# A change to a kernel

A Trainium2 kernel in raw Bass. Each change is traced through the code before it is run; then its result is given, and at the end why.

## The inputs

From the reference program:

~~~python
kernel_name = 'mk_cond_seq_d4_seqx_r8_38a781'
~~~

The reference program's inputs, by name, type and shape:

~~~text
x: float32 [32, 128, 144]
cond_1152: float32 [32, 144]
L0_cond_w_adaln: float32 [144, 864]
L0_cond_b_adaln: float32 [864]
L0_cond_w_qkv: float32 [144, 432]
L0_cond_b_qkv: float32 [432]
L0_cond_w_proj: float32 [144, 144]
L0_cond_b_proj: float32 [144]
L0_cond_w_gate: float32 [144, 4]
L0_cond_w1: float32 [4, 144, 576]
L0_cond_b1: float32 [4, 576]
L0_cond_w2: float32 [4, 576, 144]
L0_cond_b2: float32 [4, 144]
L1_cond_W_qkv: float32 [144, 432]
L1_cond_b_qkv: float32 [432]
L1_cond_W_proj: float32 [144, 144]
L1_cond_b_proj: float32 [144]
L1_cond_W_fc1: float32 [144, 576]
L1_cond_b_fc1: float32 [576]
L1_cond_W_fc2: float32 [576, 144]
L1_cond_b_fc2: float32 [144]
L1_cond_W_ada: float32 [144, 864]
L1_cond_b_ada: float32 [864]
L2_cond_g1: float32 [1]
L2_cond_g2: float32 [1]
L2_cond_qkv_w: float32 [432, 144]
L2_cond_qkv_b: float32 [432]
L2_cond_qg: float32 [1]
L2_cond_kg: float32 [1]
L2_cond_proj_w: float32 [144, 144]
L2_cond_proj_b: float32 [144]
L2_cond_fc1_w: float32 [576, 144]
L2_cond_fc1_b: float32 [576]
L2_cond_fc2_w: float32 [144, 576]
L2_cond_fc2_b: float32 [144]
L2_cond_ada_w: float32 [864, 144]
L2_cond_ada_b: float32 [864]
L3_cond_qkv_w: float32 [144, 432]
L3_cond_qkv_b: float32 [432]
L3_cond_proj_w: float32 [144, 144]
L3_cond_proj_b: float32 [144]
L3_cond_fc1_w: float32 [144, 576]
L3_cond_fc1_b: float32 [576]
L3_cond_fc2_w: float32 [576, 144]
L3_cond_fc2_b: float32 [144]
L3_cond_ada_w: float32 [144, 864]
L3_cond_ada_b: float32 [864]
~~~

## The kernel

This version passes the check below. Parts that the changes do not touch are left out, as marked.

~~~python
import math
from contextlib import ExitStack
from functools import partial
import concourse.bass as bass
from concourse import mybir
F32 = mybir.dt.float32
F32R = mybir.dt.float32r
BF16 = mybir.dt.bfloat16
I32 = mybir.dt.int32
ALU = mybir.AluOpType
ACT = mybir.ActivationFunctionType
AX = mybir.AxisListType
B, T, C = 32, 128, 144
H, D = 16, 9
HID = 576
E = 4
L = 4
G = 4
NG = B // G
TG = G * T
CM = 128
CR_CH = C - CM
REM = 4 * CR_CH + 2
QK_ROWS = 96
QK_DIMS = QK_ROWS // H
KS = 6 * D
TB = T // H
TOK_V = [96, 48]
MASK = -1e30
KT = HID // 128 + 1
TAIL = HID - 128 * (KT - 1)
PAD = 128 - TAIL
VS = D + 1
VW = H * VS + 32
CR = 64
# ... lines 36 to 42 stand in the diff
def norm_order():
    order = [0, 1, 2]
    for l in range(L):
# ... lines 46 to 60 left out
    more = l < L - 1
# ... lines 62 to 73 left out
def slot_of(k):
    l, which, g = k // 16, k % 16 // 8, k % 8
    if which == 0 and g < 3:
        return g if l == 0 else 2
    return g % 2
def build(nc, io):
    ctx = ExitStack()
    with ctx:
        def sb(name, shape, dt=F32):
            return ctx.enter_context(nc.sbuf_tensor(name, shape, dt))
        def sem(name):
            return ctx.enter_context(nc.semaphore(name))
# ... lines 86 to 89 left out
        masks = sb("masks", [128, 2])
# ... lines 91 to 97 left out
        wfc1_t = sb("wfc1", [CM, E * HID + PAD])
        wfc1 = wfc1_t[:, 0:E * HID].rearrange("p (e n) -> p e n", e=E)
        wfc2 = sb("wfc2", [128, E, KT, C])
        wgate = sb("wgate", [CM, E])
        rqkv = sb("rqkv", [REM, L, 3 * C], F32R)
        rproj = sb("rproj", [REM, L, C], F32R)
        rfc1_t = sb("rfc1", [REM, E * HID + PAD], F32R)
        rfc1 = rfc1_t[:, 0:E * HID].rearrange("p (e n) -> p e n", e=E)
# ... lines 106 to 114 left out
        hT = sb("hT", [CM, 3, TG])
        hmod = sb("hmod", [REM - 2, TG])
        hhi = sb("hhi", [REM - 2, TG], F32R)
        hr = sb("hr", [REM, 3, TG], F32R)
# ... lines 119 to 127 left out
        OT = sb("OT", [128, 2, 4, T])
# ... lines 129 to 135 left out
        hid = sb("hid", [128, KT, TG])
        acc = On
# ... lines 138 to 165 left out
        mods_r = qk_f[0:2 * B, at2 + L * 6 * C:at2 + L * 6 * C + 2 * (REM - 2)] \
            .rearrange("b (s k c) -> b s k c", s=2, c=CR_CH)
        NST = 3
        wtmp = hid_f[0:REM, NST * HID:NST * HID + HID].bitcast(F32R)
        stage = hid_f[0:REM, 0:NST * HID].rearrange("p (s n) -> p s n", s=NST)
        pairs = [ctx.enter_context(nc.psum_tensor(f"banks{2 * i}", [128, 2, 512], F32)) for i in range(4)]
        bank = [pairs[i // 2][:, i % 2, :] for i in range(8)]
# ... lines 173 to 176 left out
        q_si, q_id, q_c, q_w0 = sem("q_si"), sem("q_id"), sem("q_c"), sem("q_w0")
        q_wp = sem("q_wp")
        q_x, q_x4 = [sem(f"q_x{i}") for i in range(4)], sem("q_x4")
        q_ada = [sem(f"q_ada{l}") for l in range(L)]
        q_w1 = sem("q_w1")
# ... lines 182 to 187 stand in the diff
        q_vw, q_vr, q_mask = sem("q_vw"), sem("q_vr"), sem("q_mask")
        q_g = [sem("q_g0"), sem("q_g1")]
        s_ada, s_ht, s_hr, s_qk, s_qt = sem("s_ada"), sem("s_ht"), sem("s_hr"), sem("s_qk"), sem("s_qt")
        s_v, s_sm, s_mt, s_st, s_pv = sem("s_v"), sem("s_sm"), sem("s_mt"), sem("s_st"), sem("s_pv")
        s_otok, s_ont, s_onr, s_pj = sem("s_otok"), sem("s_ont"), sem("s_onr"), sem("s_pj")
        s_fc1, s_y, s_lg, s_vt = sem("s_fc1"), sem("s_y"), sem("s_lg"), sem("s_vt")
        a_si, a_gt, a_ht, a_p1, a_qt = sem("a_si"), sem("a_gt"), sem("a_ht"), sem("a_p1"), sem("a_qt")
        a_sq, a_exp, a_v, a_ot, a_ont = sem("a_sq"), sem("a_exp"), sem("a_v"), sem("a_ot"), sem("a_ont")
        a_gelu, a_ha, a_oa, a_vt = sem("a_gelu"), sem("a_ha"), sem("a_oa"), sem("a_vt")
        d_set, d_wa, d_ws, d_mod, d_stat = sem("d_set"), sem("d_wa"), sem("d_ws"), sem("d_mod"), sem("d_stat")
        d_mv, d_hm, d_hr, d_rep = sem("d_mv"), sem("d_hm"), sem("d_hr"), sem("d_rep")
        d_r1, d_sm, d_mt, d_rec = sem("d_r1"), sem("d_sm"), sem("d_mt"), sem("d_rec")
        d_on, d_onr, d_gate, d_ss = sem("d_on"), sem("d_onr"), sem("d_gate"), sem("d_ss")
        d_nw, d_qn, d_top, d_cw, d_y = sem("d_nw"), sem("d_qn"), sem("d_top"), sem("d_cw"), sem("d_y")
# ... lines 202 to 207 stand in the diff
        for l in range(1, L):
            chunks += [("qkv", l), ("proj", l)]
        NEAR = 2
        EARLY = len(chunks)
# ... lines 212 to 217 stand in the diff
            return i % NST if i < EARLY else i - EARLY
        def written(n):
            return 64 * (n + 1) if n < 24 else 64 * 24 + 192 * (n + 1 - 24)
        def fetched(n):
            return 144 * (n // 3 + 1)
        def normal(k):
# ... lines 224 to 230 stand in the diff
            rows = KS if l < 3 else KS + TB
            tile = qk[64 * s:64 * s + rows, side, n % 3]
            if l < 3:
                return tile[:, 4 * c + i, T * b:T * b + T]
            at = (G * c + b) * TG
            return tile.rearrange("r h t -> r (h t)")[:, at + i:at + TG:4]
        @block.sync
        def _(sp):
            def load_chunk(i, q=sp):
                what, k = chunks[i]
                n = WIDTH[what]
                done = q_st[i % NST] if i < EARLY else q_late[i - EARLY]
                if NST <= i < EARLY:
                    sp.wait_ge(d_ws, CR + i - NST + 1)
                src, bias = io.rest(what, k)
                q.dma_start(stage[0:4 * CR_CH, staged(i), 0:n], src.unsqueeze(0).to_broadcast([4, CR_CH, n])) \
                    .then_inc(done, 16)
                if bias is not None:
                    q.dma_start(stage[4 * CR_CH:REM, staged(i), 0:n], bias.unsqueeze(0).to_broadcast([2, n])) \
                        .then_inc(done, 16)
            def load_ada(l):
                sp.dma_start(ada[:, l, :], io.ada_w[l][0:CM, :]).then_inc(q_ada[l], 16)
                sp.dma_start(adar[0:CR_CH, l, :], io.ada_w[l][CM:C, :]).then_inc(q_ada[l], 16)
                sp.dma_start(adar[CR_CH:CR_CH + 1, l, :], io.ada_b[l].unsqueeze(0)).then_inc(q_ada[l], 16)
# ... lines 255 to 257 left out
            xv = io.x.rearrange("b t c -> t b c")
# ... lines 259 to 261 left out
            sp.dma_start(wqkv[:, 0, :], io.qkv_w[0][0:CM, :]).then_inc(q_w0, 16)
# ... lines 263 to 268 left out
            def load_first(k, done):
                sp.dma_start(wfc1[:, slot("fc1", k), :], io.mlp(k)[0][0:CM, :]).then_inc(done, 16)
            def load_second(k, done):
                _, w2, b2 = io.mlp(k)
                at = slot("fc1", k)
# ... lines 274 to 280 stand in the diff
                    load_first(k, q_w1)
                else:
                    load_second(k, q_w1)
                if g == 0:
                    sp.dma_start(wgate[:], io.gate_w[0:CM, :]).then_inc(q_w1, 16)
            def late_weights():
# ... lines 287 to 292 stand in the diff
                sp.dma_start(gbuf[:, i1 % 2, :, :].rearrange("t b c -> t (b c)"),
                             gate_scr[l, w, G * g:G * g + G, :].rearrange("b c -> (b c)").unsqueeze(0)
                             .to_broadcast([T, G * C])).then_inc(q_g[i1 % 2], 16)
            def write_parts(l, n):
# ... lines 297 to 300 left out
                for m in range(3):
# ... lines 302 to 304 left out
                    for side in range(2):
                        a = max(0, QK_DIMS * m - D * side)
                        b = min(D, QK_DIMS * (m + 1) - D * side)
                        if a >= b:
                            continue
                        r0 = H * (a + D * side) - QK_ROWS * m
                        src = parts[r0:r0 + H * (b - a), m]
                        if l < 3:
                            sp.dma_start(qk_scr[p, side, :, a:b].rearrange("a d h t -> (d h) a t"), src).then_inc(q_w, 16)
# ... lines 314 to 317 left out
            def read_parts(l, n):
# ... lines 319 to 328 left out
                for s in range(2):
                    r0 = 64 * s
                    for part in range(3):
                        rows = (3 - part) * D
# ... lines 333 to 361 left out
            def attention(l):
                n0, m0 = 8 * l, 16 * l
                if l == 0:
# ... lines 365 to 371 left out
                    load_gates(0)
# ... lines 373 to 380 left out
                for g in range(8):
# ... lines 382 to 386 left out
                    load_gates(m0 + g + 1)
                    if l == 0:
                        far_weights(g)
                    if l == 0 and 1 <= g <= 4:
                        for i in range(3 + 2 * g, 5 + 2 * g):
# ... lines 392 to 397 stand in the diff
                        load_second(l - 1, q_w2[l - 1])
            def mlp(l):
                m0, n = 16 * l + 8, 8 * l + 8
# ... lines 401 to 407 stand in the diff
                        sp.dma_start(wproj[:, g, :], io.proj_w[g][0:CM, :]).then_inc(q_wq[g - 1], 16)
                    if l < 3 and l != 1 and g in (4, 6):
                        write_parts(l + 1, n + (g - 4) // 2)
                        read_parts(l + 1, n + (g - 4) // 2)
                    if l == 1 and g == 6:
                        write_parts(l + 1, n)
# ... lines 414 to 419 stand in the diff
                            .then_inc(q_out, 16)
            for l in range(L):
                attention(l)
                mlp(l)
            sp.wait_ge(q_out, 16 * NG)
# ... lines 425 to 431 stand in the diff
                if l:
                    pe.wait_ge(d_ms, CR + l)
                    pe.wait_ge(a_gt, CR + l)
                for w in range(2):
                    out, cols = bank[7][B * w:B * w + B, 0:3 * C], slice(3 * C * w, 3 * C * w + 3 * C)
                    pe.matmul(out, si[:], ada[:, l, cols], start=True, stop=False)
                    mm = pe.matmul(out, sir[:], adar[:, l, cols], start=False, stop=True)
                mm.then_inc(s_ada, 1)
            def turn_mods(l):
# ... lines 441 to 445 left out
                for s in range(2):
                    mm = pe.transpose(bank[4][0:REM - 2, 2 * B * (s + 2):2 * B * (s + 3)],
                                      mods_r[:, s].rearrange("b k c -> b (k c)"), ident[0:2 * B, 0:2 * B])
                mm.then_inc(s_mod, 1)
            def t_main(k, o):
                i = NTH[k]
                pe.wait_ge(*normal(k))
                for b in range(G):
                    mm = pe.transpose(bank[o][:, T * b:T * b + T], xn[:, i % 2, b, 0:CM], ident[:])
                mm.then_inc(s_ht, 1)
            def t_rem(k, o):
                i = NTH[k]
                pe.wait_ge(g_xr, CR + i + 1)
                for b in range(G):
                    mm = pe.transpose(bank[o][0:REM - 2, T * b:T * b + T],
# ... lines 461 to 465 left out
            def q_and_k(l, n, m, o):
                out = bank[o][0:QK_ROWS, :]
                if l == 2:
                    pe.wait_ge(d_qn, CR + 8 * (n - 16) + (8 if m else 4))
                    qs, _ = by_token(n)
                    for b in range(G):
                        mm = pe.transpose(out[:, T * b:T * b + T], qs[:, b, QK_ROWS * m:QK_ROWS * m + QK_ROWS], ident[:])
# ... lines 473 to 482 left out
            def q_and_k_by_token(n, b, o):
                k = 32 + n % 8
                wait_normed(k)
                at = slice(T * b, T * b + T)
# ... lines 487 to 512 left out
            def scores_for_max(l, U):
# ... lines 514 to 518 left out
                for i in range(4):
                    for s in range(2):
                        mm = pe.matmul(bank[s][:, T * i:T * i + T], operand(l, 0, n, U, s, i),
# ... lines 522 to 528 left out
            def scores(l, U):
# ... lines 530 to 532 left out
                for i in range(4):
                    at = slice(T * i, T * i + T)
# ... lines 535 to 537 left out
                    for s in range(2):
                        half = slice(64 * s, 64 * s + 64)
                        mm = pe.matmul(bank[2 + s][:, at], pick[half, 4 * (u % 2) + i, :], mT[half, u // 2, :],
                                       start=False, stop=True)
                mm.then_inc(s_st, 1)
            def weigh(U):
# ... lines 544 to 546 left out
                for s in range(2):
                    for i in range(4):
                        h = 8 * s + 4 * (u % 2) + i
                        mm = pe.matmul(bank[4][32 * i:32 * i + 32, T * s:T * s + T],
                                       V[:, n % 3, u // 2, VS * h:VS * h + 32],
                                       prob[:, 2 * (U % 2) + s, T * i:T * i + T], start=True, stop=True)
                mm.then_inc(s_pv, 1)
            def to_tokens(nb):
                pe.wait_ge(a_ot, CR + 2 * nb + 2)
                for c in range(4):
                    mm = pe.transpose(bank[7][:, T * c:T * c + T], OT[:, nb % 2, c, :], ident[:])
                mm.then_inc(s_otok, 1)
            def on_main(n, o):
                pe.wait_ge(d_on, CR + 4 * (n + 1))
                for b in range(G):
                    mm = pe.transpose(bank[o][:, T * b:T * b + T], On[:, b, 0:CM], ident[:])
                mm.then_inc(s_ont, 1)
            def on_rem(n, o):
                pe.wait_ge(g_ox, CR + n + 1)
                for b in range(G):
                    mm = pe.transpose(bank[o][0:REM - 2, T * b:T * b + T], Onr[:, b].rearrange("t r c -> t (r c)"), ident[:])
                mm.then_inc(s_onr, 1)
            def project(l, n, q, o):
                if n == 0:
                    pe.wait_ge(q_wp, 16)
                    pe.wait_ge(d_ws, CR + NEAR)
                pe.wait_ge(a_ont, CR + n + 1)
                pe.wait_ge(d_onr, CR + n + 1)
                for b in (2 * q, 2 * q + 1):
                    out, at = bank[o][:, C * (b % 2):C * (b % 2) + C], slice(T * b, T * b + T)
                    pe.matmul(out, OnT[:, at], wproj[:, l, :], start=True, stop=False)
                    mm = pe.matmul(out, onr[:, at], rproj[:, l, :], start=False, stop=True)
# ... lines 579 to 586 stand in the diff
                scores(l, U0)
            def attention(l):
                n0, m0, last = 8 * l, 16 * l, 64 * l + 64
                if l == 0:
# ... lines 591 to 595 left out
                    pe.wait_ge(d_ws, CR + 1)
# ... lines 597 to 630 left out
                for g in range(8):
                    n, m = n0 + g, m0 + g
                    new = turned_at(l, g)
                    for u in range(UNITS):
                        U = UNITS * n + u
# ... lines 636 to 721 left out
            def by_token_unit(g, u, n, m, new):
# ... lines 723 to 734 left out
                if u == 5 and g < 6:
                    pe.wait_ge(d_r1, CR + 3 * (n + 2) + 3)
                    values(2, n + 2, 0, 6)
                    if g:
                        pe.wait_ge(d_gate, CR + 2 * m)
# ... lines 740 to 751 left out
            def mlp(l):
                m0, N = 16 * l + 8, 8 * l + 8
                M = 16 * l + 16
                if l == 0:
                    pe.wait_ge(q_w1, 16 * (1 + 4 * E))
                    pe.wait_ge(d_ws, CR + EARLY + 1)
                if l >= 1:
                    pe.wait_ge(q_w2[l - 1], 16 * 4)
                if l == 1:
                    pe.wait_ge(d_ws, CR + len(chunks) + 2)
                pe.wait_ge(a_exp, CR + 8 * N)
                def first(e, f0, h, tiles):
                    for t in tiles:
                        i, at = f0 + t, HID * fc1_slot(l, e) + 128 * t
                        pe.wait_ge(a_gelu, CR + i - 1)
# ... lines 767 to 772 stand in the diff
                        if g == 0 and e == 0:
                            pe.wait_ge(a_ot, CR + UNITS * N)
                            pe.wait_ge(d_gate, CR + 2 * m0 - 2)
                        elif l == 0:
                            pe.wait_ge(d_y, CR + Y_OF[0] * g + 2 * e + q - 1)
                        else:
                            pe.wait_ge(d_gate, CR + 2 * i1 + q - 1)
                    for t in range(KT):
                        if b == 0:
                            pe.wait_ge(a_gelu, CR + f0 + t + 1)
                        rows = 128 if t < KT - 1 else TAIL + 1
                        mm = pe.matmul(bank[4 + q][:, C * (b % 2):C * (b % 2) + C], hid[0:rows, t, T * b:T * b + T],
                                       wfc2[0:rows, k, t, :], start=(t == 0), stop=(t == KT - 1))
                    if b % 2:
                        mm.then_inc(s_y, 1)
                def gate_logits(g, h):
                    pe.wait_ge(d_top, CR + 2 * g)
                    if g == 0:
                        pe.wait_ge(d_sm, CR + 8 * N)
                    for b in range(G):
                        out, at = bank[0][:, E * b:E * b + E], slice(T * b, T * b + T)
                        pe.matmul(out, hT[:, h, at], wgate[:], start=True, stop=False)
                        mm = pe.matmul(out, hr[0:REM - 2, h, at], rgate[:], start=False, stop=True)
                    mm.then_inc(s_lg, 1)
# ... lines 797 to 820 left out
                def after_tile(g, t):
                    if g == 0 and t == 1:
                        pe.wait_ge(d_mt, CR + 4 * N)
                        pe.wait_ge(d_on, CR + 4 * N - 1)
                        to_tokens(4 * N - 1)
                    if g == 0 and t == 2:
                        pe.wait_ge(a_ht, CR + 4 * (NTH[m0 + 1] + 1))
                        on_main(N - 1, 6)
                    if g == 0 and t == 3:
                        on_rem(N - 1, 7)
                    if l < 3 and g in (5, 7) and t == 1:
                        n = N + (g - 5) // 2
                        if l == 1:
                            pe.wait_ge(a_qt, CR + 4 * (n - 16) + 3)
                            values(l + 1, n, 0, 7)
                            pe.wait_ge(a_qt, CR + 4 * (n - 16) + 4)
                            values(l + 1, n, 1, 6)
                        else:
                            make = values_by_dim if l == 2 else partial(values, l + 1)
                            pe.wait_ge(d_r1, CR + 3 * n + 2)
                            make(n, 0, 6)
                            pe.wait_ge(d_r1, CR + 3 * n + 3)
                            make(n, 1, 7)
                    if l == 2 and g == 7 and t == 3:
                        pe.wait_ge(a_vt, CR + 3)
                        values(3, N, 0, 6)
                        pe.wait_ge(a_vt, CR + 4)
                        values(3, N, 1, 7)
                    if l == 1 and g == 6 and t == 1:
                        pe.wait_ge(d_hm, CR + 4 * (NTH[M + 1] + 1))
                        q_and_k(2, N, 1, 7)
                    if l == 1 and g == 6 and t == 3:
                        pe.wait_ge(d_r1, CR + 3 * N + 1)
                        q_and_k(2, N, 2, 6)
                    if t == 4 and g > 0 and turned_mlp(l, g):
                        turn(turned_mlp(l, g)[0], *before(g))
                def after_seq(g, b):
                    first_of = turned_mlp(l, g)[0] if turned_mlp(l, g) else None
                    if l < 3 and g in (3, 5) and b == 1:
                        i = NTH[first_of]
                        turn(M + (g - 3) // 2, (a_ht, CR + 4 * (i + 1)), (d_hm, CR + 4 * (i + 1)))
                    if l == 1 and g in (4, 6):
                        n = N + (g - 4) // 2
                        o = 7 - b % 2
                        if b == 0:
                            pe.wait_ge(d_hm, CR + 4 * (NTH[first_of] + 1))
                        elif b == 1:
                            pe.wait_ge(a_ht, CR + 4 * (NTH[first_of] + 1))
                        else:
                            pe.wait_ge(a_qt, CR + 4 * (n - 16) + b - 1)
# ... lines 871 to 881 stand in the diff
                    if l == 1 and g in (5, 7) and b == 3:
                        pe.wait_ge(a_ht, CR + 4 * (NTH[M + (g - 3) // 2] + 1))
                        q_and_k(2, N + (g - 5) // 2, 0, 6)
                    if l in (0, 2) and g in (4, 6) and b > 0:
                        n = N + (g - 4) // 2
                        if b == 1:
                            pe.wait_ge(d_hm, CR + 4 * (NTH[first_of] + 1))
                        elif b == 2:
                            pe.wait_ge(a_ht, CR + 4 * (NTH[first_of] + 1))
                        else:
                            pe.wait_ge(d_r1, CR + 3 * n + 1)
                        q_and_k(l + 1, n, b - 1, 7 if b != 2 else 6)
# ... lines 894 to 903 stand in the diff
                                after_tile(g, t)
                        for b in range(G):
                            second(e, g, f0, b)
                            if e == (E - 1 if l == 0 and g == 7 else 0):
                                after_seq(g, b)
                        if g == 0 and e == 0:
                            project(l, N - 1, 0, 6)
                            project(l, N - 1, 1, 7)
# ... lines 912 to 928 left out
        def _(act):
# ... lines 930 to 932 left out
            def mod_main(k, o, seqs=range(G)):
# ... lines 934 to 937 left out
                for b in seqs:
                    at = G * g + b
# ... lines 940 to 1000 left out
            def attention(l):
# ... lines 1002 to 1023 left out
                for g in range(8):
# ... lines 1025 to 1027 left out
                    for u in range(UNITS):
                        U = UNITS * n + u
# ... lines 1030 to 1055 left out
            def mlp(l):
                m0, N = 16 * l + 8, 8 * l + 8
# ... lines 1058 to 1061 left out
                def after_tile(g, t):
                    if g == 0 and t == 3:
                        out_main(N - 1, 6)
                    if l < 3 and g in (5, 7) and t == 2:
                        n = N + (g - 5) // 2
                        if l == 2:
                            values_by_dim_out(n, 0, 6)
                            values_by_dim_out(n, 1, 7)
                        else:
                            values_out(l + 1, n, 0, 7 if l == 1 else 6)
                            values_out(l + 1, n, 1, 6 if l == 1 else 7)
                    if l == 2 and g == 7 and t == 4:
                        values_out(3, N, 0, 6)
                        values_out(3, N, 1, 7)
                    if l == 1 and g == 6 and t in (2, 4):
                        part1(N, t // 2, 7 if t == 2 else 6)
                def after_tiles(g):
                    if g == 0:
                        out_rem(N - 1, 7)
                    for k in turned_mlp(l, g):
                        mod_main(k, 6)
                        round_rem(k)
                    if l == 1 and g in (4, 6):
                        for b in range(G):
                            head_squares(N + (g - 4) // 2, b, 7 - b % 2)
                    if l == 1 and g in (5, 7):
                        part1(N + (g - 5) // 2, 0, 6)
                    if l in (0, 2) and g in (4, 6):
# ... lines 1090 to 1098 stand in the diff
                            if t == 0:
                                act.wait_ge(s_y, CR + y0)
                            act.activation(hid[0:rows, t, :], bank[2 + i % 2][0:rows, :], func).then_inc(a_gelu, 1)
                            if e == 0:
                                after_tile(g, t)
                        if e == 0:
                            after_tiles(g)
                if l == 1:
                    part1(N + 1, 1, 7)
                    part1(N + 1, 2, 6)
                    act.wait_ge(s_y, CR + y_base[2])
# ... lines 1110 to 1115 left out
            act.dma_start(si[:], io.cT[0:CM]).then_inc(q_si, 16)
            act.dma_start(ident[:], io.ident).then_inc(q_id, 16)
            act.wait_ge(d_set, CR + 1)
            act.dma_start(sir[0:CR_CH], io.cT[CM:C]).then_inc(q_si, 16)
            act.dma_start(masks[:], io.masks).then_inc(q_id, 16)
# ... lines 1121 to 1123 left out
            src, bias = io.rest(*chunks[1])
            act.dma_start(stage[0:4 * CR_CH, 1, 0:C], src.unsqueeze(0).to_broadcast([4, CR_CH, C])).then_inc(q_st[1], 16)
            act.dma_start(stage[4 * CR_CH:REM, 1, 0:C], bias.unsqueeze(0).to_broadcast([2, C])).then_inc(q_st[1], 16)
            act.dma_start(wproj[:, 0, :], io.proj_w[0][0:CM, :]).then_inc(q_wp, 16)
            act.dma_start(maskf, io.block_mask).then_inc(q_c, 16)
            for i, a in enumerate(io.gains):
                act.dma_start(gains[:, i:i + 1], a.unsqueeze(0).to_broadcast([128, 1])).then_inc(q_c, 16)
            for l in range(L):
                attention(l)
                mlp(l)
        @block.vector
        def _(dve):
            for x in (d_set, d_wa, d_ws, d_mod, d_stat, d_mv, d_hm, d_hr, d_r1, d_sm, d_mt, d_rec, d_on, d_onr, d_gate,
                      d_ss, d_nw, d_qn, d_top, d_cw, d_y, d_rep, d_xn, d_ms):
                dve.sem_inc(x, CR)
            def split_chunk(i):
                what, k = chunks[i]
                n = WIDTH[what]
                rows = REM - 2 if what == "gate" else REM
                if i < EARLY:
                    dve.wait_ge(q_st[i % NST],
                                sum((16 if chunks[x][0] == "gate" else 32) for x in range(i % NST, i + 1, NST)))
                else:
                    dve.wait_ge(q_late[i - EARLY], 32)
                st = stage[0:rows, staged(i), 0:n]
                out = rgate[:] if what == "gate" else SPLIT[what][:, slot(what, k), :]
                dve.wait_ge(d_ws, CR + (i if i < EARLY else i + 1))
                dve.tensor_copy(wtmp[0:rows, 0:n], st).then_inc(d_wa, 1)
# ... lines 1152 to 1157 stand in the diff
            def stats(k, seqs=range(G)):
                i, g = NTH[k], k % 8
                if k >= 8:
# ... lines 1161 to 1169 left out
            def normalise(k):
# ... lines 1171 to 1176 left out
                for b in range(G):
                    x = X[:, G * g + b, :]
                    if l == 2:
                        dve.tensor_scalar(xn[:, p, b, :], x, rstd[:, p, b:b + 1], None, ALU.mult).then_inc(d_xn, 1)
                    else:
                        dve.tensor_scalar(xn[:, p, b, :], x, mv[:, p, b, 0:1], rstd[:, p, b:b + 1],
                                          ALU.subtract, ALU.mult).then_inc(d_xn, 1)
            def mod_rem(k, o):
# ... lines 1185 to 1187 left out
                for b in range(G):
                    at = G * g + b
# ... lines 1190 to 1211 left out
            def head_factors(n):
                r = n - 16
                s, y, t = (a[:].rearrange("t b h -> t (b h)") for a in (ss, rs, rt))
                done = CR + 12 * r
# ... lines 1216 to 1268 left out
            def gated(i1, q, src):
                dve.wait_ge(q_g[i1 % 2], 16 * (i1 // 2 + 1))
                dve.wait_ge(g_x, CR + 2 * i1 + q - 1)
                dve.tensor_tensor(gx[:, q, :, :], src, gbuf[:, i1 % 2, 2 * q:2 * q + 2, :], ALU.mult) \
                    .then_inc(d_gate, 1)
            def pair_of(o):
                return bank[o][:, 0:2 * C].rearrange("t (b c) -> t b c", b=2)
            def attention(l):
                n0, m0, last = 8 * l, 16 * l, 64 * l + 64
# ... lines 1278 to 1308 left out
                    split_chunk(1)
                    dve.wait_ge(q_x[3], 16)
                    stats(3)
# ... lines 1312 to 1318 stand in the diff
                for g in range(8):
                    n, m = n0 + g, m0 + g
                    new = turned_at(l, g)
                    nxt = turned_at(l, g + 1) if g < 6 else 16 * l + 8 + g - 4
                    q0 = 2 if l == 2 else 0
                    for u in range(UNITS):
                        U = UNITS * n + u
                        if u % 2 == 1 and U + 3 < last:
# ... lines 1327 to 1329 left out
                        if U + AHEAD < last:
# ... lines 1331 to 1341 left out
                        if u in (3, 4) and g > 0:
                            dve.wait_ge(s_pj, CR + 2 * (n - 1) + u - 2)
                            gated(m - 1, u - 3, pair_of(5))
# ... lines 1345 to 1349 left out
                            head_sums(n + 3)
                            head_factors(n + 3)
                        if l == 0 and u in (6, 7) and g < 6 and (g, u) != (1, 7):
# ... lines 1353 to 1360 stand in the diff
                k0 = 16 * g
                cnt = [0]
                def link(ins):
# ... lines 1364 to 1366 left out
                dve.wait_ge(d_y, CR + y_base[0] + Y_OF[0] * g)
# ... lines 1368 to 1371 left out
                for e in range(E):
                    ins = dve.memset(rank[:, :, e], float(E - 1 - e))
                link(ins)
                for d in range(1, E):
                    lo, hi = slice(0, E - d), slice(d, E)
                    link(dve.tensor_tensor(cmpb[:, :, lo], lg[:, :, lo], lg[:, :, hi], ALU.is_ge))
                    link(dve.tensor_tensor(rank[:, :, lo], rank[:, :, lo], cmpb[:, :, lo], ALU.subtract))
                    link(dve.tensor_tensor(rank[:, :, hi], rank[:, :, hi], cmpb[:, :, lo], ALU.add))
# ... lines 1380 to 1388 left out
            def mlp(l):
                m0, N = 16 * l + 8, 8 * l + 8
                def experts(g, e, q):
                    y0 = Y_OF[0] * g
# ... lines 1393 to 1403 left out
                def first_maxima():
                    for U in range(UNITS * N, UNITS * N + AHEAD):
                        head_max(l + 1, U)
                for g in range(8):
                    i1 = m0 + g
# ... lines 1409 to 1425 left out
                    if l == 1 and g in (4, 6):
                        head_sums(N + (g - 4) // 2)
                        head_factors(N + (g - 4) // 2)
                        for side in range(2):
                            head_norms(N + (g - 4) // 2, side)
# ... lines 1431 to 1437 left out
                    if g == 0:
                        for q in range(2):
                            dve.wait_ge(s_pj, CR + 2 * N - 1 + q)
                            gated(m0 - 1, q, pair_of(6 + q))
                    if l == 0:
                        for e in range(1, E):
                            if g == 7 and e == E - 1:
                                first_maxima()
# ... lines 1446 to 1457 stand in the diff
                    head_sums(N + 2)
                    head_factors(N + 2)
            def mods_out(l):
                dve.wait_ge(s_ada, CR + l + 1)
                if l:
                    dve.wait_ge(s_mod, CR + l)
                src = bank[7][0:2 * B, 0:2 * C].rearrange("b (s c) -> b s c", s=2)
                dve.tensor_copy(mods_m, src[:, :, 0:CM])
                dve.tensor_copy(mods_r, src[:, :, CM:C].unsqueeze(2).to_broadcast([2 * B, 2, 4, CR_CH])).then_inc(d_ms, 1)
            def take_mods(l):
                dve.wait_ge(s_mod, CR + l + 1)
                for out, src in ((modm[:, l], bank[4][:, 0:4 * B]), (modr[:, l], bank[4][0:REM - 2, 4 * B:8 * B])):
# ... lines 1470 to 1472 left out
                    ins = dve.tensor_scalar(out[:, :, 1, :], src[:, :, 1, :], 1.0, None, ALU.add)
                ins.then_inc(d_mod, 1)
            def set_up():
# ... lines 1476 to 1484 left out
                dve.tensor_scalar(g12[:], gains[:, 0:2], float(C) ** 0.5, None, ALU.mult).then_inc(d_set, 1)
# ... lines 1486 to 1496 left out
        def _(pool):
# ... lines 1498 to 1556 left out
            def add_to_x(i1):
                g = i1 % 8
                for q in range(2):
                    pool.wait_ge(d_gate, CR + 2 * i1 + q + 1)
                    x = X[:, G * g + 2 * q:G * g + 2 * q + 2, :]
                    pool.tensor_tensor(x, x, gx[:, q, :, :], ALU.add).then_inc(g_x, 1)
            def attention(l):
                n0, m0 = 8 * l, 16 * l
# ... lines 1565 to 1592 left out
            def mlp(l):
                m0, N = 16 * l + 8, 8 * l + 8
                for g in range(8):
                    if g == 0:
                        copy_rest(N - 1)
                    if l == 0:
                        pool.wait_ge(d_top, CR + 2 * g + 2)
                        pool.tensor_tensor(cw[:], ebase[:], lg[:], ALU.pow).then_inc(g_ew, 1)
                    if l == 1 and g == 6:
                        pool.wait_ge(g_x, CR + 2 * (m0 + 6))
                        parts23(N, 1)
                        parts23(N, 2)
                    for k in prepared_mlp(l, g):
                        factor(k)
                    if l in (0, 2) and g in (4, 6):
                        for m in range(3):
                            parts23(N + (g - 4) // 2, m)
                    if l == 1 and g in (5, 7):
                        parts23(N + (g - 5) // 2, 0)
                    for k in prepared_mlp(l, g):
                        copies(k)
# ... lines 1614 to 1620 stand in the diff
                    parts23(N + 1, 2)
            pool.memset(V[:], 0.0).then_inc(g_zero, 1)
            pool.memset(ebase[:], math.e)
# ... lines 1624 to 1628 left out
            for l in range(L):
                attention(l)
                mlp(l)
class Inputs:
    pass
def kernel(**inputs):
# ... lines 1635 to 1639 left out
    def put(name, a):
        a = np.ascontiguousarray(a)
        arrays["in_" + name] = a
        return nc.dram_tensor("in_" + name, list(a.shape), F32, kind="ExternalInput").ap()
# ... lines 1644 to 1646 left out
    io = Inputs()
    io.x = given("x")
    io.cT = given("cond_1152", turned=True)
    io.ident = put("ident", np.eye(128, dtype=np.float32))
    masks = np.zeros((128, 2), np.float32)
    masks[CR_CH:2 * CR_CH, 0] = masks[3 * CR_CH:4 * CR_CH, 0] = -1.0
    masks[2 * CR_CH:4 * CR_CH, 1] = masks[REM - 1, 1] = -1.0
    io.masks = put("masks", masks)
    own = np.arange(T)[None, :] // 4 % TB == np.arange(TB)[:, None]
    io.block_mask = put("block_mask", np.stack([np.where(own, 0.0, MASK), own], axis=1).astype(np.float32))
    io.gains = [given("L2_cond_" + x) for x in ("g1", "g2", "qg", "kg")]
# ... lines 1658 to 1680 left out
    w1, b1, w2, b2 = (given("L0_cond_" + x) for x in ("w1", "b1", "w2", "b2"))
# ... lines 1682 to 1684 left out
    io.ada_w, io.ada_b = [w for w, _ in ada], [b for _, b in ada]
    io.qkv_w, io.proj_w = [w for w, _ in qkv], [w for w, _ in proj]
    io.gate_w = given("L0_cond_w_gate")
# ... lines 1688 to 1692 left out
    io.rest = rest
    io.mlp = lambda k: (fc1[k][0], fc2[k][0], fc2[k][1])
    io.out = nc.dram_tensor("out", [B, T, C], F32, kind="ExternalOutput").ap()
# ... lines 1696 to 1698 left out
~~~

## The check

Each version is built for the chip and then run in the instruction-level simulator with its race detector on. The run must end, and the outputs must be finite and agree with the reference within bounds. A version can fail by a data race, a semaphore race, a deadlock, NaN or inf, wrong values, a read of memory that it has not written, or a refusal by the build. The simulator fills memory that was never written with NaN and refuses most reads of bytes that still belong to an earlier tile. The race detector takes semaphore waits and drains, with what follows from them, as order. Queue order serves between TensorE's matmuls and transposes, except in the row-tile case below; on another engine it does not order a compute instruction's write after an earlier compute instruction's read, whatever the distance. It also counts as data races, when nothing orders them, two engines on one PSUM bank and 32-partition quadrant, reads included; two matmuls from different row tiles of one tiling mode into one bank and quadrant; and two Pool instructions in which different Q7 cores both read or both write the same 16 partitions, the cores being counted from each operand's start partition. A wait on an engine's compute instruction covers its earlier compute instructions. Most reads of SBUF or PSUM bytes last written under another tensor's name are refused, padding included.

## Change 1, to the kernel above

~~~diff
--- before.py
+++ after.py
@@ -36,7 +36,7 @@
 LN_EPS = 1e-6
 RMS_EPS2 = 1e-24
 MAGIC = 0x5F3759DF
-FC1_OF = [E * KT, KT, KT, KT]
+PAIR_T = 2 * KT - 1
 Y_OF = [E * 2, 2, 2, 2]
 UNITS = 8
 AHEAD = 5
@@ -182,6 +182,7 @@
         q_st = [sem(f"q_st{i}") for i in range(NST)]
         q_late, q_w2 = [sem(f"q_late{i}") for i in range(L - 1)], [sem(f"q_w2{i}") for i in range(L - 1)]
         q_wq = [sem(f"q_wq{i}") for i in range(L - 1)]
+        q_b2r = sem("q_b2r")
         q_gs, q_out = [sem(f"q_gs{l}") for l in range(L)], sem("q_out")
         q_w = sem("q_w")
         q_r = [[sem(f"q_r{r}{s}") for s in range(2)] for r in range(3)]
@@ -202,6 +203,7 @@
         g_zero, g_set, g_ra, g_rb, g_rc = sem("g_zero"), sem("g_set"), sem("g_ra"), sem("g_rb"), sem("g_rc")
         g_rd, g_rs, g_xn, g_xr, g_p2, g_p3 = sem("g_rd"), sem("g_rs"), sem("g_xn"), sem("g_xr"), sem("g_p2"), sem("g_p3")
         g_x, g_ew, g_ox, d_xn = sem("g_x"), sem("g_ew"), sem("g_ox"), sem("d_xn")
+        s_k = sem("s_k")
         s_mod, d_ms = sem("s_mod"), sem("d_ms")
         block = ctx.enter_context(nc.Block())
         chunks = [("qkv", 0), ("proj", 0), ("gate", 0)] + [("fc1", L - 1 + e) for e in range(E)]
@@ -212,6 +214,8 @@
         chunks += [("fc1", l - 1) for l in range(1, L)]
         WIDTH = {"qkv": 3 * C, "proj": C, "fc1": HID, "gate": E}
         SPLIT = {"qkv": rqkv, "proj": rproj, "fc1": rfc1}
+        b2r = rqkv[REM - 2:REM, 0, :]
+        tails = rfc1[:, E - 1, :]
         def slot(what, k):
             return k - (L - 1) if what == "fc1" and k >= L - 1 else k
         def staged(i):
@@ -224,7 +228,9 @@
             return (d_xn, CR + 4 * (NTH_DVE[k] + 1)) if k in NTH_DVE else (g_xn, CR + 4 * (NTH_POOL[k] + 1))
         def fc1_slot(l, e):
             return e if l == 0 else l - 1
-        fc1_base = [8 * sum(FC1_OF[:l]) for l in range(L + 1)]
+        fc1_base = [0] + [8 * E * KT + 4 * PAIR_T * l for l in range(L)]
+        def tile_of(l, g, t):
+            return fc1_base[l] + PAIR_T * (g // 2) + (KT - 1) * (g % 2) + t
         y_base = [8 * sum(Y_OF[:l]) for l in range(L + 1)]
         def operand(l, side, n, U, s, i):
             b, c = U % UNITS // 2, U % 2
@@ -274,7 +280,8 @@
                 sp.dma_start(wfc2[:, at, 0:KT - 1, :], w2[0:128 * (KT - 1), :].rearrange("(k p) c -> p k c", p=128)) \
                     .then_inc(done, 16)
                 sp.dma_start(wfc2[0:TAIL, at, KT - 1, :], w2[128 * (KT - 1):HID, :]).then_inc(done, 16)
-                sp.dma_start(wfc2[TAIL:TAIL + 1, at, KT - 1, :], b2.unsqueeze(0)).then_inc(done, 16)
+                last = b2.unsqueeze(0) if k >= L - 1 else w2[128 * (KT - 1):HID, :]
+                sp.dma_start(wfc2[TAIL:TAIL + last.shape[0], at, KT - 1, :], last).then_inc(done, 16)
             def far_weights(g):
                 k = L - 1 + g // 2
                 if g % 2 == 0:
@@ -287,6 +294,11 @@
                 sp.wait_ge(s_y, CR + y_base[1])
                 for i in range(EARLY, len(chunks)):
                     load_chunk(i)
+            def second_biases():
+                sp.wait_ge(d_ws, CR + EARLY + 2)
+                for k in range(L - 1):
+                    sp.dma_start(stage[REM - 2:REM, 0, C * k:C * k + C], io.mlp(k)[2].unsqueeze(0).to_broadcast([2, C])) \
+                        .then_inc(q_b2r, 16)
             def load_gates(i1):
                 l, w, g = i1 // 16, i1 % 16 // 8, i1 % 8
                 sp.wait_ge(d_gate, CR + 2 * i1 - 2)
@@ -392,6 +404,8 @@
                             load_chunk(i)
                     if l == 1 and g == 0:
                         late_weights()
+                    if l == 1 and g == 4:
+                        second_biases()
                     if l and g == 2:
                         load_first(l - 1, q_w2[l - 1])
                     if l and g == 3:
@@ -401,7 +415,7 @@
                 if l == 2:
                     masks_in()
                 for g in range(8):
-                    if g < 7 or l < 3:
+                    if l == 0 or g % 2 == 0:
                         load_gates(m0 + g + 1)
                     if l == 0 and g in (1, 2, 3):
                         sp.dma_start(wqkv[:, g, :], io.qkv_w[g][0:CM, :]).then_inc(q_wq[g - 1], 16)
@@ -414,6 +428,8 @@
                         read_parts(l + 1, n)
                     if l == 2 and g in (5, 7):
                         turn_values(n + (g - 5) // 2)
+                    if l and g % 2 and (g < 7 or l < 3):
+                        load_gates(m0 + g + 1)
                     if l == 3:
                         sp.wait_ge(g_x, CR + 2 * (m0 + g + 1))
                         sp.dma_start(io.out.rearrange("b t c -> t b c")[:, G * g:G * g + G, :], X[:, G * g:G * g + G, :]) \
@@ -425,7 +441,7 @@
         @block.tensor
         def _(pe):
             for x in (s_ada, s_ht, s_hr, s_qk, s_qt, s_v, s_sm, s_mt, s_st, s_pv, s_otok, s_ont, s_onr, s_pj, s_fc1,
-                      s_y, s_lg, s_vt, s_mod):
+                      s_y, s_lg, s_vt, s_mod, s_k):
                 pe.sem_inc(x, CR)
             def layer_mods(l):
                 pe.wait_ge(q_ada[l], 48)
@@ -579,8 +595,10 @@
                 mm.then_inc(s_pj, 1)
             def start_layer(l):
                 U0 = 64 * l
+                if l == 3:
+                    pe.wait_ge(q_mask, 16 * 12)
                 for i in range(AHEAD):
-                    if l in (0, 2):
+                    if l != 1:
                         scores_for_max(l, U0 + i)
                     if i in (2, 4):
                         turn_max((U0 + i) // 2 - 1)
@@ -767,6 +785,51 @@
                         pe.matmul(bank[2 + i % 2][:], wfc1_t[:, at:at + 128], hT[:, h, :], start=True, stop=False)
                         pe.matmul(bank[2 + i % 2][:], rfc1_t[:, at:at + 128], hr[:, h, :], start=False, stop=True) \
                             .then_inc(s_fc1, 1)
+                def first_of_pair(g, t):
+                    i, at, h = tile_of(l, g, t), HID * (l - 1) + 128 * t, slot_of(m0 + g)
+                    pe.wait_ge(a_gelu, CR + i - 1)
+                    pe.matmul(bank[2 + i % 2][:], wfc1_t[:, at:at + 128], hT[:, h, :], start=True, stop=False)
+                    pe.matmul(bank[2 + i % 2][:], rfc1_t[:, at:at + 128], hr[:, h, :], start=False, stop=True) \
+                        .then_inc(s_fc1, 1)
+                def first_tails(g):
+                    i, at = tile_of(l, g, KT - 1), HID * (l - 1) + 128 * (KT - 1)
+                    pe.wait_ge(a_gelu, CR + i - 1)
+                    for side in range(2):
+                        pe.matmul(bank[2 + i % 2][TAIL * side:TAIL * side + TAIL, :], wfc1_t[:, at:at + TAIL],
+                                  hT[:, slot_of(m0 + g - 1 + side), :], start=True, stop=False)
+                    for side in range(2):
+                        at = 3 * TAIL * (l - 1) + TAIL * (1 - side)
+                        mm = pe.matmul(bank[2 + i % 2][:], tails[:, at:at + 128], hr[:, slot_of(m0 + g - 1 + side), :],
+                                       start=False, stop=(side == 1))
+                    mm.then_inc(s_fc1, 1)
+                def sums(g, b):
+                    return bank[4 * (g % 2) + b // 2][:, C * (b % 2):C * (b % 2) + C]
+                def open_sums(g):
+                    if g:
+                        pe.wait_ge(d_gate, CR + 2 * (m0 + g) - 2)
+                    if g == 0:
+                        pe.wait_ge(d_sm, CR + 8 * N)
+                    elif g == 1:
+                        pe.wait_ge(a_ot, CR + UNITS * N)
+                    bias = b2r[:, C * (l - 1):C * l].unsqueeze(1).to_broadcast([2, 2, C])
+                    for q in range(2):
+                        pe.matmul(bank[4 * (g % 2) + q][:, 0:2 * C], hr[REM - 2:REM, 0, 0:T], bias, start=True, stop=False)
+                def second_main(g, b):
+                    for t in range(KT - 1):
+                        if b == 0:
+                            pe.wait_ge(a_gelu, CR + tile_of(l, g, t) + 1)
+                        mm = pe.matmul(sums(g, b), hid[:, t, T * b:T * b + T], wfc2[:, l - 1, t, :], start=False, stop=False)
+                    if b == G - 1:
+                        mm.then_inc(s_k, 1)
+                def second_tails(g):
+                    pe.wait_ge(a_gelu, CR + tile_of(l, g, KT - 1) + 1)
+                    for b in range(G):
+                        for side in range(2):
+                            rows = slice(TAIL * side, TAIL * side + TAIL)
+                            mm = pe.matmul(sums(g - 1 + side, b), hid[rows, KT - 1, T * b:T * b + T],
+                                           wfc2[rows, l - 1, KT - 1, :], start=False, stop=(b % 2 == 1))
+                            if b % 2:
+                                mm.then_inc(s_y, 1)
                 def second(e, g, f0, b):
                     k, q, i1 = fc1_slot(l, e), b // 2, m0 + g
                     if b % 2 == 0:
@@ -871,11 +934,9 @@
                         q_and_k_by_token(n, b, o)
                     if l < 3 and g == 4 and b == 0:
                         pe.wait_ge(q_wq[l], 32)
-                    if l in (0, 2) and g == 7:
-                        if b == 0 and l == 0:
+                    if l == 0 and g == 7:
+                        if b == 0:
                             pe.wait_ge(d_top, CR + 2 * 8)
-                        if b == 0 and l == 2:
-                            pe.wait_ge(q_mask, 16 * 12)
                         scores_for_max(l + 1, UNITS * N + b)
                         if b == 3:
                             scores_for_max(l + 1, UNITS * N + 4)
@@ -894,10 +955,26 @@
                 for g in range(8):
                     h = slot_of(m0 + g)
                     wait_normed(m0 + g)
-                    if l == 0:
-                        gate_logits(g, h)
-                    for e in range(E if l == 0 else 1):
-                        f0 = fc1_base[l] + FC1_OF[l] * g + KT * e
+                    if l:
+                        for t in range(KT - 1):
+                            first_of_pair(g, t)
+                            after_tile(g, t)
+                        if g % 2:
+                            first_tails(g)
+                        after_tile(g, KT - 1)
+                        open_sums(g)
+                        for b in range(G):
+                            second_main(g, b)
+                            after_seq(g, b)
+                        if g % 2:
+                            second_tails(g)
+                        if g == 0:
+                            project(l, N - 1, 0, 6)
+                            project(l, N - 1, 1, 7)
+                        continue
+                    gate_logits(g, h)
+                    for e in range(E):
+                        f0 = E * KT * g + KT * e
                         for t in range(KT):
                             first(e, f0, h, (t,))
                             if e == 0:
@@ -1090,9 +1167,25 @@
                         for m in range(3):
                             part1(N + (g - 4) // 2, m, 6 if m == 1 else 7)
                 for g in range(8):
-                    for e in range(E if l == 0 else 1):
-                        f0 = fc1_base[l] + FC1_OF[l] * g + KT * e
-                        y0 = y_base[l] + Y_OF[l] * g + 2 * e
+                    if l:
+                        for t in range(KT - 1 + g % 2):
+                            i = tile_of(l, g, t)
+                            act.wait_ge(s_fc1, CR + i + 1)
+                            if t == 0 and g == 0:
+                                act.wait_ge(s_y, CR + y_base[l])
+                            if t == 0:
+                                act.wait_ge(s_k, CR + 8 * (l - 1) + g)
+                            elif t == KT - 1:
+                                act.wait_ge(s_y, CR + y_base[l] + 2 * g - 2)
+                            act.activation(hid[:, t, :], bank[2 + i % 2][:], func).then_inc(a_gelu, 1)
+                            after_tile(g, t)
+                        if g % 2 == 0:
+                            after_tile(g, KT - 1)
+                        after_tiles(g)
+                        continue
+                    for e in range(E):
+                        f0 = E * KT * g + KT * e
+                        y0 = Y_OF[0] * g + 2 * e
                         for t in range(KT):
                             i, rows = f0 + t, min(128, HID - 128 * t)
                             act.wait_ge(s_fc1, CR + i + 1)
@@ -1152,6 +1245,17 @@
                 dve.wait_ge(d_wa, CR + i + 1)
                 dve.scalar_tensor_tensor(out, wtmp[0:rows, 0:n].bitcast(F32), masks[0:rows, 1:2], st,
                                          ALU.mult, ALU.add).then_inc(d_ws, 1)
+            def split_biases():
+                dve.memset(tails.bitcast(F32), 0.0).then_inc(d_wa, 1)
+                dve.wait_ge(q_b2r, 16 * (L - 1))
+                dve.wait_ge(d_ws, CR + len(chunks) + 1)
+                st, tmp = stage[REM - 2:REM, 0, 0:(L - 1) * C], wtmp[REM - 2:REM, 0:(L - 1) * C]
+                dve.tensor_copy(tmp, st).then_inc(d_wa, 1)
+                dve.wait_ge(d_wa, CR + len(chunks) + 2)
+                for k in range(L - 1):
+                    dve.tensor_copy(tails[:, 3 * TAIL * k + TAIL:3 * TAIL * k + 2 * TAIL], rfc1[:, k, 128 * (KT - 1):HID])
+                dve.scalar_tensor_tensor(b2r, tmp.bitcast(F32), masks[REM - 2:REM, 1:2], st, ALU.mult, ALU.add) \
+                    .then_inc(d_ws, 1)
             def ones_row(done):
                 dve.wait_ge(d_ws, CR + done)
                 dve.memset(hid[TAIL:TAIL + 1, KT - 1, :], 1.0).then_inc(d_ws, 1)
@@ -1312,7 +1416,7 @@
                 if l == 1:
                     dve.wait_ge(d_gate, CR + 2 * m0)
                 for U in range(64 * l, 64 * l + AHEAD):
-                    if l in (0, 2):
+                    if l != 1:
                         head_max(l, U)
                     if U % 2 == 0 and U > 64 * l:
                         max_out(U // 2 - 1)
@@ -1353,8 +1457,8 @@
                             split_chunk((2 if g < 2 else 1) + 2 * g + u - 6)
                         if l == 1 and u == 7 and 2 <= g < 5:
                             split_chunk(EARLY + g - 2)
-                            if g == 4:
-                                ones_row(len(chunks) + 1)
+                        if l == 1 and u == 7 and g == 5:
+                            split_biases()
             def top2(g):
                 dve.wait_ge(s_lg, CR + g + 1)
                 lv = bank[0][:, 0:G * E].rearrange("t (b e) -> t b e", e=E)
@@ -1446,12 +1550,13 @@
                             for q in range(2):
                                 experts(g, e, q)
                         dve.wait_ge(d_y, CR + Y_OF[0] * (g + 1))
-                    if l == 2 and g == 7:
-                        first_maxima()
-                    for q in range(2):
-                        if l:
-                            dve.wait_ge(s_y, CR + y_base[l] + 2 * g + q + 1)
-                        gated(i1, q, acc[:, 2 * q:2 * q + 2, :] if l == 0 else pair_of(4 + q))
+                    if l == 0:
+                        for q in range(2):
+                            gated(i1, q, acc[:, 2 * q:2 * q + 2, :])
+                    elif g % 2:
+                        for x in range(4):
+                            dve.wait_ge(s_y, CR + y_base[l] + 2 * (g - 1) + 2 * (x % 2) + 2)
+                            gated(i1 - 1 + x // 2, x % 2, pair_of(4 * (x // 2) + x % 2))
                 if l == 1:
                     rest1(N + 1, 1, 7)
                     rest1(N + 1, 2, 6)
@@ -1614,7 +1719,9 @@
                         pool.wait_ge(g_xr, CR + NTH[k] + 1)
                     if g == 0:
                         add_to_x(m0 - 1)
-                    add_to_x(m0 + g)
+                    if l == 0 or g % 2:
+                        for x in range(2 if l else 1):
+                            add_to_x(m0 + g - (1 - x if l else 0))
                 if l == 1:
                     pool.wait_ge(g_x, CR + 2 * (m0 + 8))
                     parts23(N + 1, 1)
~~~

### Trace

1. Hunks in order.
- `PAIR_T = 2*KT-1` replaces `FC1_OF`. KT=5, TAIL=64, so PAIR_T=9.
- New semaphores `q_b2r`, `s_k`. `b2r` names rqkv rows 64:66 of slot 0. `tails` names rfc1 slot 3.
- `fc1_base` is now [0,160,196,232,268], with `tile_of`.
- The wfc2 tail of layers 1 to 3 gets rows 64:128 as a second copy, in place of b2.
- `second_biases` fills stage slot 0, rows 64:66.
- The `load_gates` order changes; `start_layer` runs `scores_for_max` for l=3 too.
- PE: paired tails, sums in banks 0,1 (even g) and 4,5 (odd g). ACT, DVE and Pool follow the pairs.
- `split_biases` replaces the second `ones_row`.

2. Tile numbers. For l=1, g=0 gives 160..163, g=1 gives 164..167 and tail 168, g=2 begins at 169. g=7 ends at 160+27+4+4=195, and l=2 starts at 196. Does every `s_fc1` and `a_gelu` count agree? ACT runs `range(KT - 1 + g % 2)`, which is 4 then 5 tiles, or 36 per layer. PE issues the same. Layer 0 gives 8·4·5=160. The counts match.

3. The d_ws and d_wa counts. There are 3+4+6=13 early chunks and 3 late ones. d_ws is 13, then 14 after the first ones row, then 17 after the late chunks. `split_biases` waits `d_ws, CR + len(chunks) + 1`=17 and raises it to 18; PE waits 18 at l=1. d_wa stands at 16; memset gives 17, copy gives 18, and the wait is 18. Both the memset and wtmp are therefore visible before the later writes and reads.

4. Stage slot 0 reuse. `sp.wait_ge(d_ws, CR + EARLY + 2)`=15 means late chunk 0, which uses slot 0, is finished. Three DMAs give 48, and DVE waits 16·3. DVE splits that chunk at g=2, before its wait at g=5, so there is no cycle. Width 3·144=432 equals rqkv's 3C. Row 64 has mask 0 (high part) and row 65 has -1 (residue). All operands start at partition 64.

5. Are `b2r` and `tails` dead storage? rqkv slot 0 belongs to layer 0. rfc1 slot 3 belongs to expert 3 of layer 0, and layers 1 to 3 use slots 0..2. DVE has by then taken layer 0's `s_y` results, so PE's reads are behind it. The three tail groups take 3·192=576 columns, exactly HID.

6. `first_tails`. Side 0 writes partitions 0:64 and side 1 writes 64:128, each with start=True; the Trainium skill's PSUM page says the clear covers only the written quadrants, so neither wipes the other. The rest matmul for side 0 reads columns [tail, zeros], and for side 1 [zeros, tail]. Each half receives its own sequence group, and the other half adds zero. hT slots: g-1 is even, slot 0; g is slot 1. Could slot 0 be overwritten early? Group g+1 is turned in `after_tile(g, KT-1)`, after `first_tails(g)` on PE, and ACT writes hT after that turn. The groups M, M+1 and M+2 of the next layer use slot 2.

7. `second_tails`. Side 0 reads hid rows 0:64 into banks 0,1; side 1 reads rows 64:128 into banks 4,5. Two row tiles of one mode meet no common bank here. `open_sums` has K=2 and `second_main` K=128, which are other modes. s_y rises in the order (b1,s0), (b1,s1), (b3,s0), (b3,s1). DVE waits for 2 and then 4 of these: `2 * (x % 2) + 2`. Correct for both sides. Both banks were opened over all 288 columns by the bias matmul, so later matmuls accumulate.

8. hid reuse. ACT at t=0 waits `s_k` = 8(l-1)+g, so `second_main(g-1)` has finished with tiles 0..3. At t=4 it waits for s_y of the previous pair. For g=1 that is y_base, for g=3 y_base+4. Right. The removed ones row is not missed: partition 64 of the tail tile is now gelu output, and its weight row is a w2 row.

9. Sum banks between pairs. `open_sums(2)` waits d_gate = 2·m0+2, which covers the reads of banks 0,1 for m0. `open_sums(3)` waits 2·m0+4, which covers banks 4,5. g=0 waits d_sm for banks 0,1, and g=1 waits a_ot for bank 4. Its d_gate value 2·m0 also covers the earlier bank 5 reads.

10. Gates. At even g, `load_gates(m0+g+1)` waits for gates through m0+g-1, all from the previous pair. At odd g it waits through m0+g-1, the first half of this pair, and both gates of the pair are already loaded. At l=3, g=0 the output waits g_x for m0, which needs gate m0+1, issued just before. Pool adds the first half and then the second, and `gated` for x=2 waits for the first add. No cycle appears. When `prepared_mlp` asks for M is in unprinted lines; M is turned at g=3 and its X is ready in g=1.

11. The layer change. Banks 0,1 of g=6 are read by DVE only after `second_tails(7)`. `start_layer(l+1)` then writes banks 0,1 through `scores_for_max`. Is a wait on d_gate between them? `start_layer` shows only the q_mask wait. The opening of `scores_for_max` and the lines of PE's attention before the loop are left out. An old d_sm value would not order this, and row tile 64 of the scores goes into bank 1 after row tile 0 of the tails. The printed code neither closes this nor shows the absence of a wait.

12. Operand rules. The K=2 matmul starts both operands at partition 64, a legal row tile, and both are F32R. N=2·144=288 stays within a bank. DMA counts on `q_w2` remain 4 per layer.

13. Weighing. Counts, aliases, PSUM opening and pairing agree everywhere they are printed. The riskiest access is the first `scores_for_max` of layers 2 and 3 into banks 0,1; its order depends on unprinted lines, and should it be missing, the result would be a race. Among the printed risky accesses, banks 0,1 reopened in `open_sums` are closed by `pe.wait_ge(d_gate, CR + 2 * (m0 + g) - 2)`. The forecast is a pass, with a data race at the layer change as the main alternative.

Verdict before the run: it passes the check (chance of passing: 56 in 100).

### Result

The version failed with a data race.

~~~text
PsumBankConflict: PSUM bank conflict (core 0): PE WRITE(banks0) and the earlier PE WRITE(banks0) both use PSUM bank 1, partitions 0-31, and nothing orders them: the earlier instruction is PE instruction #9467 and engine PE is only synchronized with PE instructions through #9442. PSUM collision: two Tensor Engine matmuls from different row tiles (stationary operands at SBUF partitions 0 and 64, tiling mode 64x128) write the same PSUM bank quadrant (partitions 0-127 and 0-127) without ordering. The PE array runs different row tiles of one tiling mode concurrently; on trn2 this is NRT error 1004 (PSUM_COLLISION) at 4 or more fp32 columns per matmul and silently wrong sums at 1-2 columns.
Prior Instruction I-14160 :  PE Matmult out=[dt.float32@banks0_set+656:[[1024, 128], [1, 144]]] in=[dt.float32@wfc2_set+1296:[[2880, 64], [1, 144]], dt.float32@hid_set+2432:[[2560, 64], [1, 128]]] start_tensor_calc=False stop_tensor_calc=True tile_size=(64, 128) tile_position=(0, 0)  update:S[s_y]++1
Current Instruction I-14168 :  PE Matmult out=[dt.float32@banks0_set+512:[[1024, 128], [1, 128]]] in=[dt.bfloat16@qk_set+1585152:[[24576, 62], [4, 128]], dt.bfloat16@qk_set+1572864:[[24576, 62], [4, 128]]] start_tensor_calc=True stop_tensor_calc=True tile_size=(64, 128) tile_position=(64, 0) 
~~~

## Why change 1 failed

Another version passed the same check. Against the failing version:

~~~diff
--- before.py
+++ after.py
@@ -597,6 +597,8 @@
                 U0 = 64 * l
                 if l == 3:
                     pe.wait_ge(q_mask, 16 * 12)
+                if l > 1:
+                    pe.wait_ge(d_gate, CR + 2 * (16 * l - 1))
                 for i in range(AHEAD):
                     if l != 1:
                         scores_for_max(l, U0 + i)
~~~

At the end of layer 2's MLP, `second_tails(7)` writes the sums of group 6. For b=3, side 0, `sums(g - 1 + side, b)` is bank 1 from column 144: `banks0_set+656`, with `hid` rows 0:64, row tile 0 (I-14160). `start_layer(3)` follows. Its `scores_for_max` writes bank 1 with s=1, whose operand starts at partition 64 and has 54+8=62 rows (I-14168). Both matmuls run in mode 64x128, and PE was synchronized only through #9442, before #9467. By the message and the PSUM page, queue order does not cover two row tiles of one mode in one bank and quadrant.

In the passing kernel the sums lay in `bank[4 + q]`, and layer 3's first maxima ran in `after_seq` at g=7, so banks 0 and 1 held no sums.

The repair waits for `d_gate, CR + 2 * (16 * l - 1)`, offset 94 at l=3: both gates of group 46. The second of them follows DVE's wait for offset 80+12+2+2=96 of `s_y`, the last tail. That orders the tails, and also DVE's reads of banks 0 and 1 before the scores overwrite them. It cures the fault. A chip would be harmed: the PSUM page and the message both give error 1004 or, at 1-2 columns, silently wrong sums.

The trace in hindsight. Step 11 stood at the very place and even named "row tile 64 of the scores goes into bank 1 after row tile 0 of the tails". It then left the question open, and step 13 made it only an alternative to a pass.

The assumption was that some older wait might serve. The printed diff spoke against that. `sums` moves the even groups into banks 0 and 1, and the changed `if l != 1:` adds layer 3 to `start_layer`, with only the `q_mask` wait moved along. The waits that the change did not touch were written while the MLP of layers 1 to 3 put its sums in `bank[4 + q]`, so they had no reason to name these tails. The new waits on `d_gate` stand only in `open_sums`, and none follows `second_tails(7)`.

Step 7's remark that the two row tiles meet no common bank holds inside `second_tails` only. The same wait was added for l=2. The message does not name that boundary, so a fault there is not shown. The counts in steps 2, 3 and 10 hold. Step 10's remark that the output of m0 needs gate m0+1 is false, though harmless: `add_to_x(m0)` waits only for the two `d_gate` counts of m0, and DVE makes these before it waits for gate m0+1.

To carry over. When a change moves accumulations into other PSUM banks or splits them into row tiles, follow each bank to its next writer across the layer boundary and, where that writer is another row tile of the same mode in the same bank and quadrant, require a semaphore wait or an explicit drain that implies the last tile's completion, since TensorE queue order does not serve there.
